# A change to a kernel

A Trainium2 kernel in raw Bass. Each change is traced through the code before it is run; then its result is given, and at the end why.

## The inputs

From the reference program:

~~~python
kernel_name = 'mk_pixart_seq_d4_seqx_r8_3824c5'
~~~

The reference program's inputs, by name, type and shape:

~~~text
x: float32 [16, 256, 128]
cond_1024: float32 [16, 128]
ctx_1024: float32 [16, 1601, 128]
L0_xcond_W_mod: float32 [128, 768]
L0_xcond_b_mod: float32 [768]
L0_xcond_W_qkv: float32 [128, 384]
L0_xcond_b_qkv: float32 [384]
L0_xcond_W_proj: float32 [128, 128]
L0_xcond_b_proj: float32 [128]
L0_xcond_W_qc: float32 [128, 128]
L0_xcond_b_qc: float32 [128]
L0_xcond_W_kvc: float32 [128, 256]
L0_xcond_b_kvc: float32 [256]
L0_xcond_W_cproj: float32 [128, 128]
L0_xcond_b_cproj: float32 [128]
L0_xcond_W_mlp1: float32 [128, 512]
L0_xcond_b_mlp1: float32 [512]
L0_xcond_W_mlp2: float32 [512, 128]
L0_xcond_b_mlp2: float32 [128]
L1_xcond_ln_gamma: float32 [128]
L1_xcond_ln_beta: float32 [128]
L1_xcond_Wq: float32 [128, 128]
L1_xcond_Wk: float32 [128, 128]
L1_xcond_Wv: float32 [128, 128]
L1_xcond_router_W: float32 [384, 3]
L1_xcond_router_b: float32 [3]
L1_xcond_e_w1: float32 [3, 384, 256]
L1_xcond_e_b1: float32 [3, 256]
L1_xcond_e_w2: float32 [3, 256, 128]
L1_xcond_e_b2: float32 [3, 128]
L1_xcond_gate_w1: float32 [384, 128]
L1_xcond_gate_b1: float32 [128]
L1_xcond_gate_w2: float32 [128, 128]
L1_xcond_gate_b2: float32 [128]
L1_xcond_out_w: float32 [128, 128]
L1_xcond_out_b: float32 [128]
L2_xcond_Wq: float32 [128, 128]
L2_xcond_bq: float32 [128]
L2_xcond_Wkv: float32 [128, 256]
L2_xcond_bkv: float32 [256]
L2_xcond_Wp: float32 [128, 128]
L2_xcond_bp: float32 [128]
L2_xcond_Wss_q: float32 [128, 256]
L2_xcond_bss_q: float32 [256]
L2_xcond_Wss_kv: float32 [128, 256]
L2_xcond_bss_kv: float32 [256]
L3_xcond_adaln_w: float32 [128, 768]
L3_xcond_adaln_b: float32 [768]
L3_xcond_qkv_w: float32 [128, 384]
L3_xcond_qkv_b: float32 [384]
L3_xcond_sa_proj_w: float32 [128, 128]
L3_xcond_sa_proj_b: float32 [128]
L3_xcond_q_w: float32 [128, 128]
L3_xcond_q_b: float32 [128]
L3_xcond_kv_w: float32 [128, 256]
L3_xcond_kv_b: float32 [256]
L3_xcond_ca_proj_w: float32 [128, 128]
L3_xcond_ca_proj_b: float32 [128]
L3_xcond_fc1_w: float32 [128, 512]
L3_xcond_fc1_b: float32 [512]
L3_xcond_fc2_w: float32 [512, 128]
L3_xcond_fc2_b: float32 [128]
~~~

## The kernel

This version passes the check below. Parts that the changes do not touch are left out, as marked.

~~~python
from contextlib import ExitStack
from itertools import accumulate
import concourse.bass as bass
from concourse import mybir
F32 = mybir.dt.float32
BF16 = mybir.dt.bfloat16
I32 = mybir.dt.int32
ALU = mybir.AluOpType
ACT = mybir.ActivationFunctionType
AX = mybir.AxisListType
P = 128
B = 16
NQ = 256
QT = NQ // P
S = 1601
D = 128
# ... lines 17 to 30 left out
def after(b, per, k):
    return b * per + k + 1
def wait(eng, sem, value):
    if isinstance(value, int) and value < 1:
        return
    eng.wait_ge(sem, value)
def wait_apart(eng, sem, value, met):
    if isinstance(value, int):
        wait(eng, sem, value)
        return
    value = eng.snap(eng.to_reg(value))
    eng.wait_ge(*met)
    eng.wait_ge(sem, value)
class Semaphores:
# ... lines 45 to 48 left out
    def __call__(self, name):
        self.taken.append(self.nc.alloc_semaphore(name))
# ... lines 51 to 59 left out
    def __init__(self, name, keys, x_src, x_dst, wq, wk, wv, wo, bq, bk, bv, bo, eps, ctx=None, ctx_ln=None,
                 q_cols=None, k_cols=None, gate=None, mlp=None, after=None):
        self.name, self.keys, self.x_src, self.x_dst = name, keys, x_src, x_dst
# ... lines 63 to 70 left out
        self.mlp = mlp
        self.after = after
# ... lines 73 to 76 left out
    out, at = [], 0
# ... lines 78 to 82 left out
class Chain:
    def __init__(self, eng, sem, base):
        self.eng, self.sem, self.base, self.n = eng, sem, base, 0
    def __call__(self, ins):
        ins.then_inc(self.sem, 1)
        self.n += 1
    def join(self):
        self.eng.wait_ge(self.sem, self.base + self.n)
    def join_apart(self, met):
        wait_apart(self.eng, self.sem, self.base + self.n, met)
# ... lines 93 to 117 left out
    total, at, out = sum(weight), 0.0, []
    for it, w in zip(items, weight):
# ... lines 120 to 134 left out
        self.has_ctx = items[0][0].ctx is not None
# ... lines 136 to 145 left out
def body_plan(streams):
    marks = []
    macros = []
    for q in range(QUADS):
        for s in streams:
            full = s.keys // P
            for j in range(full // 2):
                macros.append((s, [("S", q, j, 0), ("S", q, j, 1)], [("V", q, 2 * j), ("V", q, 2 * j + 1)], None))
            if s.kt > full:
                macros.append((s, [("T", q)], [("V", q, s.kt - 1)], None))
        macros[-1] = macros[-1][:3] + (q,)
    main = []
    for m, (s, units, _, _) in enumerate(macros):
        main += [(s, 0, t) for t in units]
        prev, _, vals, ends = macros[m - 1]
        off = 0 if m else -1
        main += [(prev, off, t) for t in vals]
        if ends is not None:
            main += [(o, off, ("oev", ends)) for o in streams]
    marks += spread(main, 0.0, 1.0)
    for s in streams:
        ms, ws = [], []
        for p in range(PAIRS):
            for u, segs in enumerate(s.units):
                ms.append(("M", p, u))
                ws.append(110 + sum(width for _, _, width, _ in segs))
# ... lines 172 to 175 left out
        placed = spread([(s, 0, m) for m in ms[cut:]] + [(s, 1, m) for m in ms[:cut]], 0.0, 1.0, ws[cut:] + ws[:cut])
        marks += placed
        for pos, (_, off, m) in placed:
# ... lines 179 to 186 stand in the diff
        at(0.000, 1, "kq")
        at(0.700, 3, "ldx")
        at(0.720, 0, "ldr")
        at(0.080, 2, "ln")
        if s.has_ctx:
# ... lines 192 to 205 left out
            at(0.120, -1, "ot")
            at(0.160, -1, "proj")
            at(0.220, -1, "ln2")
# ... lines 209 to 215 stand in the diff
            at(0.310, 2, "q")
            at(0.400, 2, "k", 0)
            at(0.130, 1, "v", 0)
# ... lines 219 to 222 left out
            at(0.450, -1, "st")
    marks.sort(key=lambda m: m[0])
    return [t for _, t in marks]
def stage_list(streams):
# ... lines 227 to 230 left out
    for b in range(first, last + 1):
        for s, off, tok in plan:
            i = b + off + s.lead
            if 0 <= i < len(s.items):
# ... lines 235 to 241 stand in the diff
ACT_RING = ("S", "T", "xt", "q", "ctx", "k", "v", "Rt", "ot", "proj", "x2t", "h", "fc2")
def attention_phase(nc, nm, streams, cols_d, rows_d, ident_d):
    PROG = stage_list(streams)
    na, nd, ns, nv, no, out_before, values_before = {}, {}, {}, {}, {}, {}, {}
    for tok, s, i in PROG:
        if tok[0] in ACT_RING:
# ... lines 248 to 253 left out
        if tok[0] in ("S", "T"):
# ... lines 255 to 265 left out
        for spec, _ in s.items:
# ... lines 267 to 269 left out
        tok, key, i = unit
# ... lines 271 to 275 left out
    with Semaphores(nc) as sems, ExitStack() as ctx:
        def sb(name, shape, dt=F32):
            return ctx.enter_context(nc.sbuf_tensor(f"{nm}_{name}", shape, dt))
        def sem(name):
            return sems(f"{nm}_{name}")
# ... lines 281 to 284 left out
        ident, one = sb("ident", [P, P]), sb("one", [1, 1])
# ... lines 286 to 288 left out
        for j, spec in enumerate(specs):
# ... lines 290 to 300 left out
        for s in streams:
# ... lines 302 to 332 left out
            s.x_in, s.a_cols, s.c_in = sem(f"{m}_x_in"), sem(f"{m}_a_cols"), sem(f"{m}_c_in")
            s.ln_st, s.ln_p, s.x_ln = sem(f"{m}_ln_stats"), sem(f"{m}_ln_small"), sem(f"{m}_x_ln")
            s.c_st, s.c_p, s.c_ln = sem(f"{m}_ctx_stats"), sem(f"{m}_ctx_small"), sem(f"{m}_c_ln")
            s.q_r, s.q_mid, s.q_sp = sem(f"{m}_q_rest"), sem(f"{m}_q_mid"), sem(f"{m}_q_split")
            s.k_r, s.k_mid, s.k_sp = sem(f"{m}_k_rest"), sem(f"{m}_k_mid"), sem(f"{m}_k_split")
            s.q_st, s.k_st = sem(f"{m}_q_stacked"), sem(f"{m}_k_stacked")
            s.m_neg, s.m_bf, s.m_hl = sem(f"{m}_max_neg"), sem(f"{m}_max_bf"), sem(f"{m}_max_hi_lo")
            s.m_st = [sem(f"{m}_max_stacked0"), sem(f"{m}_max_stacked1")]
            s.d_den = sem(f"{m}_denominators")
            s.x_res, s.d_lin, s.d_x1 = sem(f"{m}_x_res"), sem(f"{m}_d_lin"), sem(f"{m}_d_x1")
            s.ln2_st, s.ln2_p, s.x_ln2 = sem(f"{m}_ln2_stats"), sem(f"{m}_ln2_small"), sem(f"{m}_x_ln2")
            s.g_p, s.g_e, s.g_h = sem(f"{m}_g_p"), sem(f"{m}_g_e"), sem(f"{m}_g_h")
            s.d_lin2, s.d_x2, s.x_out = sem(f"{m}_d_lin2"), sem(f"{m}_d_x2"), sem(f"{m}_x_out")
        consts, ones_set, biases = sem("consts"), sem("ones_set"), sem("biases")
        a_full, a_free = sem("act_ring_full"), sem("act_ring_free")
        d_full, d_free = sem("dve_ring_full"), sem("dve_ring_free")
        pv, o_ev = sem("values_done"), sem("out_moved")
# ... lines 350 to 354 left out
        def _(sp):
# ... lines 356 to 359 left out
            def rows(v):
# ... lines 361 to 375 left out
            for tok, s, i in PROG:
                k, (spec, n), w = tok[0], s.items[i], i % 2
                if k == "ldx":
# ... lines 379 to 383 left out
                    if spec.q_cols or spec.k_cols:
# ... lines 385 to 388 left out
                        sp.dma_start(s.acols[:], cols_d[n]).then_inc(s.a_cols, 16)
                elif k == "ldc":
# ... lines 391 to 393 left out
                    sp.dma_start(s.cin[:, 0:kt - 1, :], src[0:(kt - 1) * P, :].rearrange("(t p) d -> p t d", p=P)).then_inc(s.c_in, 16)
                    sp.dma_start(s.cin[0:s.last, kt - 1, :], src[(kt - 1) * P:s.keys, :]).then_inc(s.c_in, 16)
# ... lines 396 to 409 left out
                elif k == "mr":
                    half = tok[1]
                    sp.wait_ge(a_free, a_done(("Rt", half), s, i))
                    for par in range(2):
                        at = par * ROWS + MAX_ROW
                        sp.dma_start(s.qst[w][at:at + 2, 4 * half:4 * half + 4, :], s.mrow[half][par * 8:par * 8 + 8, :]).then_inc(s.m_st[half], 16)
                elif k == "ldr":
                    wait(sp, s.d_x1, i)
                    wait(sp, s.d_x2, s.mlp_to[i])
                    sp.dma_start(s.xres[:], spec.x_src[n].rearrange("(t p) d -> p t d", p=P)).then_inc(s.x_res, 16)
                    if spec.gate is not None:
                        sp.dma_start(s.gate[:], rows_d[n][spec.gate:spec.gate + 1, :].to_broadcast([P, D])).then_inc(s.x_res, 16)
                    if spec.mlp:
                        sp.dma_start(s.dcols[:], cols_d[n]).then_inc(s.x_res, 16)
                        sp.dma_start(s.dgate[:], rows_d[n][spec.mlp["gate"]:spec.mlp["gate"] + 1, :].to_broadcast([P, D])).then_inc(s.x_res, 16)
# ... lines 425 to 435 left out
        def _(dve):
# ... lines 437 to 465 left out
            for tok, s, i in PROG:
# ... lines 467 to 479 left out
                elif k == "Rn":
                    half = tok[1]
                    dve.wait_ge(d_free, nd[("M", 4 * half + 3, len(s.units) - 1), s.key, i, 1] + 1)
                    wait(dve, s.m_hl, 2 * (2 * i + half - 1))
                    dve.tensor_reduce(s.negm[half][:].rearrange("p t a b -> p (t a b)"), s.maxs[:, half].rearrange("p t a b c -> p (t a b) c"), AX.X, ALU.max,
                                      negate=True).then_inc(s.m_neg, 1)
                elif k == "ln":
                    dve.wait_ge(s.x_in, (i + 1) * 16)
                    wait(dve, s.x_ln, i * QT)
                    for t in range(QT):
                        dve.bn_stats(s.stats[:, t, :], s.xin[:, t, :]).then_inc(s.ln_st, 1)
# ... lines 491 to 493 left out
                elif k == "cs":
                    if tok[1] == 0:
                        dve.wait_ge(s.c_in, (i + 1) * 32)
                    for t in range(s.kt):
                        if t * 4 // s.kt == tok[1]:
                            rows = s.last if t == s.kt - 1 else P
                            dve.bn_stats(s.cstats[0:rows, t, :], s.cin[0:rows, t, :]).then_inc(s.c_st, 1)
                elif k == "ca":
# ... lines 502 to 504 left out
                    for t in range(s.kt):
                        rows = s.last if t == s.kt - 1 else P
                        dve.bn_aggr(s.cagg[0:rows, t, :], s.cstats[0:rows, t, :]).then_inc(s.c_st, 1)
                elif k == "o":
# ... lines 509 to 515 left out
                    dve.tensor_tensor(s.onr[:, qt, :].rearrange("p (h e) -> p h e", e=HD), src[:, :, 0:HD],
                                      s.rden[:, qt, :].unsqueeze(2).to_broadcast([P, H, HD]), ALU.mult).then_inc(d_free, 1)
                elif k == "ln2":
                    j = s.mlp_to[i]
                    dve.wait_ge(s.d_x1, i + 1)
                    wait(dve, s.x_ln2, j * QT)
                    for t in range(QT):
                        dve.bn_stats(s.st2[:, t, :], s.x1[:, t, :]).then_inc(s.ln2_st, 1)
# ... lines 524 to 530 stand in the diff
        @block.scalar
        def _(act):
            act.wait_ge(consts, 16 * N_CONSTS)
            act.wait_ge(biases, 3)
            for tok, s, i in PROG:
# ... lines 536 to 540 left out
                if k in ("S", "T"):
                    u = ns[tok, s.key, i]
                    rows = s.last if k == "T" else P
# ... lines 544 to 546 left out
                    act.activation(probs[u % RING_P][0:rows].rearrange("p a i q -> p (a i q)"), src[0:rows, :], ACT.Exp,
                                   scale=HD ** -0.5).then_inc(a_free, 1)
                elif k == "oev":
                    q = tok[1]
                    half = streams.index(s)
# ... lines 552 to 554 left out
                    act.activation(s.osb[:, q, :], obank[:, half * NQ:(half + 1) * NQ], ACT.Identity).then_inc(o_ev, 1)
                elif k == "xt":
                    act.wait_ge(a_full, N + 1)
                    if i:
                        act.wait_ge(a_full, a_done(("q",) if s.has_ctx else ("v", 0), s, i - 1))
                    if spec.q_cols:
                        act.wait_ge(s.a_cols, 16 * (s.cols_to[i] + 1))
                        act.activation(s.xmt[:], src[:, 0:NQ], ACT.Identity, bias=column(s.acols, spec.q_cols[1]),
                                       scale=column(s.acols, spec.q_cols[0])).then_inc(a_free, 1)
# ... lines 564 to 570 left out
                elif k == "ctx":
                    t0, cnt = s.groups[tok[1]]
# ... lines 573 to 577 left out
                    if spec.k_cols:
                        act.wait_ge(s.a_cols, 16 * (s.cols_to[i] + 1))
                        act.activation(dst, src[:, 0:width], ACT.Identity, bias=column(s.acols, spec.k_cols[1]),
                                       scale=column(s.acols, spec.k_cols[0])).then_inc(a_free, 1)
                    else:
                        act.activation(dst, src[:, 0:width], ACT.Identity).then_inc(a_free, 1)
                elif k == "k":
                    t0, cnt = s.groups[tok[1]]
# ... lines 586 to 591 left out
                elif k == "v":
                    t0, cnt = s.groups[tok[1]]
# ... lines 594 to 602 left out
                elif k == "Rt":
                    half = tok[1]
                    act.wait_ge(a_full, N + 1)
                    wait(act, s.m_st[half], i * 32)
                    act.activation(s.mrow[half][:], src[0:16, 0:NQ], ACT.Identity).then_inc(a_free, 1)
# ... lines 608 to 616 left out
                elif k == "x2t":
                    act.wait_ge(a_full, N + 1)
                    act.wait_ge(s.x_res, s.res_to[i + 1] * 16)
                    act.activation(s.x2t[:], src[:, 0:NQ], ACT.Identity, bias=column(s.dcols, spec.mlp["cols"][1]),
                                   scale=column(s.dcols, spec.mlp["cols"][0])).then_inc(a_free, 1)
# ... lines 622 to 635 left out
        def _(pool):
            pool.memset(mhalf[:], -0.5)
            for tok, s, i in PROG:
                k, (spec, n) = tok[0], s.items[i]
                w = spec.w
                if k == "ln":
                    pool.wait_ge(s.ln_st, 2 * QT * (i + 1))
                    pool.tensor_scalar(s.rs_v[:], s.agg[:, :, 1], spec.eps, None, ALU.add).then_inc(s.ln_p, 1)
                    pool.tensor_scalar(s.rs_m[:], s.agg[:, :, 0], -1.0, None, ALU.mult).then_inc(s.ln_p, 1)
                    pool.wait_ge(s.ln_p, 3 * i + 2)
                    pool.tensor_tensor(s.rs_y[:], s.rs_v[:], mhalf[:, 0:QT], ALU.pow).then_inc(s.ln_p, 1)
# ... lines 647 to 649 left out
                    for t in range(QT):
                        pool.tensor_scalar(s.xn[:, t, :], s.xin[:, t, :], s.rs_m[:, t:t + 1], s.rs_y[:, t:t + 1], ALU.add, ALU.mult).then_inc(s.x_ln, 1)
                elif k == "ca":
                    j = s.norm_to[i]
                    pool.wait_ge(s.c_st, 2 * s.kt * (j + 1))
                    pool.tensor_scalar(s.cs_v[:], s.cagg[:, :, 1], spec.ctx_ln, None, ALU.add).then_inc(s.c_p, 1)
                    pool.tensor_scalar(s.cs_m[:], s.cagg[:, :, 0], -1.0, None, ALU.mult).then_inc(s.c_p, 1)
# ... lines 657 to 659 left out
                    for t in range(s.kt):
                        rows = s.last if t == s.kt - 1 else P
                        pool.tensor_scalar(s.cin[0:rows, t, :], s.cin[0:rows, t, :], s.cs_m[0:rows, t:t + 1], s.cs_y[0:rows, t:t + 1],
                                           ALU.add, ALU.mult).then_inc(s.c_ln, 1)
# ... lines 664 to 670 left out
                elif k == "k":
                    t0, cnt = s.groups[tok[1]]
# ... lines 673 to 682 left out
                elif k == "Rn":
                    half = tok[1]
# ... lines 685 to 735 left out
        def _(pe):
# ... lines 737 to 744 left out
            for tok, s, i in PROG:
# ... lines 746 to 771 left out
                elif k == "V":
                    _, q, t = tok
                    tail = s.last < P and t == s.kt - 1
                    rows = s.last if tail else P
# ... lines 776 to 778 left out
                    half = streams.index(s)
# ... lines 780 to 802 left out
                elif k == "Rt":
                    half = tok[1]
# ... lines 805 to 816 left out
                elif k == "ctx":
                    t0, cnt = s.groups[tok[1]]
                    if not spec.ctx_ln:
                        pe.wait_ge(s.c_in, (i + 1) * 32)
                    for t in range(t0, t0 + cnt):
                        rows = s.last if t == s.kt - 1 else P
# ... lines 823 to 826 left out
                elif k == "k":
                    t0, cnt = s.groups[tok[1]]
# ... lines 829 to 834 left out
                elif k == "v":
                    t0, cnt = s.groups[tok[1]]
                    pe.wait_ge(a_free, a_done(("ctx", tok[1]) if s.has_ctx else ("xt",), s, i))
                    for t in range(t0, t0 + cnt):
                        rows = s.last if t == s.kt - 1 else P
# ... lines 840 to 875 left out
N_COLS = 19
N_ROWS = 5
ROUTER_ROW = 4
EXPERTS = 3
RH = 256
L0_COLS, L2_COLS, L3_COLS, L1_COLS = 0, 4, 8, 12
def modulation(nc, w, cols_d, rows_d, ident_d):
    with Semaphores(nc) as sems, ExitStack() as ctx:
        def sb(name, shape, dt=F32):
            return ctx.enter_context(nc.sbuf_tensor(f"mod_{name}", shape, dt))
        def sem(name):
            return sems(f"mod_{name}")
        ident = sb("ident", [P, P])
        cond = sb("cond", [B, D])
        half, tanh_, silu = sb("half", [B, D]), sb("tanh", [B, D]), sb("silu", [B, D])
# ... lines 891 to 895 left out
        we, be = sb("we", [P, EXPERTS, 2, D]), sb("be", [P, EXPERTS * 2])
# ... lines 897 to 900 left out
        cols, rows = sb("cols", [P, B, N_COLS]), sb("rows", [B, N_ROWS, D])
# ... lines 902 to 904 left out
        loaded, ready, made, turned, products, moved, out = (sem(n) for n in (
# ... lines 906 to 927 left out
        def _(sp):
# ... lines 929 to 931 left out
            sp.dma_start(cols_d.rearrange("b p c -> p b c"), cols[:]).then_inc(out, 16)
            sp.dma_start(rows_d, rows[:]).then_inc(out, 16)
            sp.wait_ge(out, 32)
        @block.scalar
        def _(act):
            act.wait_ge(loaded, 16 * len(loads))
            act.activation(half[:], cond[:], ACT.Copy, scale=0.5).then_inc(made, 1)
            act.wait_ge(made, 1)
            act.activation(tanh_[:], half[:], ACT.Tanh).then_inc(made, 1)
        @block.vector
        def _(dve):
            dve.memset(ones[:], 1.0).then_inc(ready, 1)
            dve.memset(rows[:], 0.0).then_inc(ready, 1)
            dve.wait_ge(made, 2)
            dve.scalar_tensor_tensor(out=silu[:], in0=tanh_[:], scalar=1.0, in1=half[:], op0=ALU.add, op1=ALU.mult).then_inc(made, 1)
            dve.wait_ge(turned, 1)
            dve.tensor_copy(silu_t[:], tbank[:, 0:B])
            dve.tensor_copy(cond_t[:], tbank[:, B:2 * B]).then_inc(turned, 1)
            dve.wait_ge(products, 1)
            for c, (_, bias, _, op, by) in enumerate(columns):
                dve.tensor_scalar(cols[:, :, c], cbank[:, c * B:(c + 1) * B], bias, by, ALU.add, op).then_inc(moved, 1)
            dve.wait_ge(products, 2)
            dve.wait_ge(ready, 2)
            for i in range(2):
                dve.tensor_copy(rows[:, 2 * i:2 * i + 2, :], rbank[i][0:B, 0:2 * D].rearrange("b (c n) -> b c n", n=D)).then_inc(moved, 1)
            dve.tensor_copy(rows[:, ROUTER_ROW, 0:EXPERTS], rbank[0][0:B, 2 * D:2 * D + EXPERTS]).then_inc(moved, 1)
        @block.tensor
        def _(pe):
            pe.wait_ge(loaded, 16 * len(loads))
            pe.wait_ge(ready, 1)
            pe.wait_ge(made, 3)
            pe.transpose(tbank[:, 0:B], silu[:], ident[0:B, 0:B])
            pe.transpose(tbank[:, B:2 * B], cond[:], ident[0:B, 0:B]).then_inc(turned, 1)
# ... lines 965 to 976 left out
def expert_layer(nc, w, x_src, x_dst, ctx_d, cols_d, rows_d, ident_d, nb):
    KEYS, KT = S, -(-S // P)
    LAST = KEYS - (KT - 1) * P
    CH = chunks_of(KEYS, 512)
    NCH = len(CH)
    TG = [(g, min(4, KT - g)) for g in range(0, KT, 4)]
    EPS = 1e-5
    FRONT = ["xt", "q", "qk", "c0", "c1", "c2", "c3"] + [f"p{qt}{g}" for qt in range(QT) for g in range(len(TG))] + ["pc", "ev"]
    BACK = ["r", "h0", "h1", "h2", "g1", "e0", "e1", "g2", "rt", "o"]
    UF, UB = len(FRONT), len(BACK)
    F_AT = {k: i for i, k in enumerate(FRONT)}
    B_AT = {k: i for i, k in enumerate(BACK)}
    FRONT_ORDER = ["ln", "xt", "q", "qk", "c0", "c1", "c2", "c3", "s0", "s1"] + [k for k in FRONT if k[0] == "p" and k != "pc"] + ["pc", "ev"]
    marks = [((i + 0.5) / len(FRONT_ORDER), ("F", k)) for i, k in enumerate(FRONT_ORDER)]
    marks += [((i + 0.4) / len(BACK), ("B", k)) for i, k in enumerate(BACK)]
    SCHED = [st for _, st in sorted(marks)]
    with Semaphores(nc) as sems, ExitStack() as ctx:
        def sb(name, shape, dt=F32):
            return ctx.enter_context(nc.sbuf_tensor(f"moe_{name}", shape, dt))
        def sem(name):
            return sems(f"moe_{name}")
        def bank(name):
            return ctx.enter_context(nc.psum_tensor(f"moe_bank_{name}", [P, 512], F32))
        ident = sb("ident", [P, P])
        wq, wk, wkt, wv = (sb(n, [P, D]) for n in ("wq", "wk", "wkt", "wv"))
        gam, bet = sb("gam", [P, 1]), sb("bet", [P, 1])
        ew1, ew2 = sb("ew1", [P, EXPERTS, 2, RH]), sb("ew2", [P, EXPERTS, 2, D])
        gw1, gw2, ow = sb("gw1", [P, 2, D]), sb("gw2", [P, D]), sb("ow", [P, D])
# ... lines 1005 to 1011 stand in the diff
        st, ag = sb("st", [P, QT, 6]), sb("ag", [P, QT, 2])
        rs_v, rs_y, rs_t = sb("rs_v", [P, QT]), sb("rs_y", [P, QT]), sb("rs_t", [P, QT])
        xn = sb("xn", [P, QT, D])
        nxt = [sb(f"nxt{i}", [P, NQ]) for i in range(2)]
        evt = [sb(f"evt{i}", [P, NQ]) for i in range(2)]
        q, qk = sb("q", [P, NQ]), sb("qk", [P, NQ])
        ct = sb("ct", [P, KEYS])
# ... lines 1019 to 1025 stand in the diff
        lx, rp = sb("lx", [P, QT, EXPERTS]), sb("rp", [P, QT, EXPERTS])
        hz, ht = sb("hz", [P, 2, NQ]), sb("ht", [P, 2, NQ])
        hh = sb("hh", [P, EXPERTS, 2, NQ])
# ... lines 1029 to 1031 left out
        g2t, g2 = sb("g2t", [P, QT, D]), sb("g2", [P, QT, D])
        y, xo = sb("y", [P, QT, D]), sb("xo", [P, QT, D])
        sbank = [bank(f"s{i}") for i in range(4)]
# ... lines 1035 to 1041 stand in the diff
        s_full, s_max, s_neg, s_exp, s_sum, s_rec, s_norm = (sem(n) for n in ("s_full", "s_max", "s_neg", "s_exp", "s_sum", "s_rec", "s_norm"))
        r_dve, r_exp = sem("r_dve"), sem("r_exp")
        h_tanh, h_out, r_acc, g_out, x_sum, x_out = (sem(n) for n in ("h_tanh", "h_out", "r_acc", "g_out", "x_sum", "x_out"))
        block = ctx.enter_context(nc.Block())
        consts_list = [(ident[:], ident_d, False), (wq[:], w["wq"], False), (wk[:], w["wk"], False), (wv[:], w["wv"], False),
                       (gam[:], w["gamma"].rearrange("(c p) -> p c", p=P), True), (bet[:], w["beta"].rearrange("(c p) -> p c", p=P), True),
                       (gw1[:], w["gate_w1"][0:2 * D].rearrange("(c p) n -> p c n", p=P), False), (gw2[:], w["gate_w2"], False),
                       (ow[:], w["out_w"], False), (rw[:], w["router_w"][0:2 * D].rearrange("(c p) n -> p c n", p=P), False),
                       (eb2[:], w["e_b2"].rearrange("(o e) n -> o e n", o=1), False), (gb2[:], w["gate_b2"].rearrange("(o n) -> o n", o=1), False),
                       (ob[:], w["out_b"].rearrange("(o n) -> o n", o=1), False)]
# ... lines 1052 to 1058 stand in the diff
        ACCS = EXPERTS - 1
        R_PER = 5
        def f_done(n, i):
# ... lines 1062 to 1064 left out
        def bank_free(eng, done, n, i, per):
            if i >= 2:
                sem_, value = done(n, i - 2)
            else:
# ... lines 1069 to 1089 stand in the diff
            wait(eng, f_full, after(n, UF, i))
            wait(eng, f_full, after(n - 1, UF, F_AT["pc"]))
            full = cnt if t0 + cnt < KT else cnt - 1
            src = fbank[i % 2][:].rearrange("p (t q) -> p t q", q=P)
            if full:
                ins = copy(pt[:, t0:t0 + full, qt, :], src[:, 0:full])
            if full < cnt:
                ins = copy(pt[0:LAST, KT - 1, qt, :], src[0:LAST, full])
            ins.then_inc(f_done(n, i)[0], 1)
        @block.sync
# ... lines 1100 to 1110 stand in the diff
                sp.dma_start(cin[:, 0:KT - 1, :], src[0:(KT - 1) * P, :].rearrange("(t p) d -> p t d", p=P)).then_inc(c_in, 16)
                sp.dma_start(cin[0:LAST, KT - 1, :], src[(KT - 1) * P:KEYS, :]).then_inc(c_in, 16)
# ... lines 1113 to 1130 stand in the diff
            dve.memset(ones[:], 1.0).then_inc(ready, 1)
            dve.wait_ge(wk_turned, 1)
# ... lines 1133 to 1143 stand in the diff
                    link.join()
# ... lines 1145 to 1151 stand in the diff
                    wait(dve, f_full, after(n, UF, i))
                    wait(dve, s_full, n * QT * NCH)
                    dve.tensor_copy(ct[:, t0 * P:t0 * P + width], fbank[i % 2][:, 0:width]).then_inc(f_done(n, i)[0], 1)
                elif k in ("s0", "s1"):
                    qt = int(k[1])
                    wait(dve, s_exp, after(n - 1, QT * NCH, QT * NCH - 1))
                    for c, (at, width) in enumerate(CH):
                        wait(dve, s_full, after(n, QT * NCH, qt * NCH + c))
                        dve.tensor_reduce(mx[:, qt, c:c + 1], sbank[c][:, 0:width], AX.X, ALU.max).then_inc(s_max, 1)
                    dve.wait_ge(s_max, after(n, QT * (NCH + 1), qt * (NCH + 1) + NCH - 1))
                    dve.tensor_reduce(nm[:, qt:qt + 1], mx[:, qt, :], AX.X, ALU.max, negate=True).then_inc(s_max, 1)
                    dve.wait_ge(s_max, after(n, QT * (NCH + 1), qt * (NCH + 1) + NCH))
                    dve.tensor_scalar(nm[:, qt:qt + 1], nm[:, qt:qt + 1], D ** -0.5, None, ALU.mult).then_inc(s_neg, 1)
# ... lines 1165 to 1172 stand in the diff
                i = B_AT[k]
                src = gbank[i % 2]
# ... lines 1175 to 1180 stand in the diff
                                            rrow[w][:].unsqueeze(1).to_broadcast([P, QT, EXPERTS]), ALU.add)
                    ins.then_inc(freed, 1)
                    dve.wait_ge(*b_done(d, i))
                    link(dve.tensor_reduce(lm[:], lg[:], AX.X, ALU.max))
                    link.join()
                    link(dve.tensor_tensor(lx[:], lg[:], lm[:].unsqueeze(2).to_broadcast([P, QT, EXPERTS]), ALU.subtract))
                    link.join()
                    dve.wait_ge(r_exp, d + 1)
                    link(dve.reduce_sum(ls[:], le[:], AX.X))
                    link.join()
                    link(dve.reciprocal(ls[:], ls[:]))
                    link.join()
                    link(dve.tensor_tensor(rp[:], le[:], ls[:].unsqueeze(2).to_broadcast([P, QT, EXPERTS]), ALU.mult))
                    link.join()
                elif k in ("h0", "h1", "h2", "g1"):
                    h = {"h0": 0, "h1": 1, "h2": 2, "g1": 3}[k]
                    dve.wait_ge(h_tanh, after(d, 4, h))
                    if k == "g1":
                        wait(dve, b_full, after(d - 1, UB, B_AT["g2"]))
                        dve.scalar_tensor_tensor(out=g1[:], in0=gt[:], scalar=1.0, in1=gz[:], op0=ALU.add, op1=ALU.mult).then_inc(h_out, 1)
                    else:
                        wait(dve, b_full, after(d - 1, UB, B_AT["e1"]))
                        dve.scalar_tensor_tensor(out=hh[:, h].rearrange("p c n -> p (c n)"), in0=ht[:].rearrange("p c n -> p (c n)"), scalar=1.0,
                                                 in1=hz[:].rearrange("p c n -> p (c n)"), op0=ALU.add, op1=ALU.mult).then_inc(h_out, 1)
                elif k in ("e0", "e1"):
# ... lines 1206 to 1209 left out
                    for e in range(EXPERTS):
# ... lines 1211 to 1221 left out
                        ins.then_inc(freed if e == EXPERTS - 1 else r_acc, 1)
                elif k == "g2":
                    dve.wait_ge(*b_done(d, i))
                    wait(dve, x_sum, d)
                    dve.tensor_scalar(g2[:], g2t[:], 0.5, 0.5, ALU.mult, ALU.add).then_inc(g_out, 1)
                elif k == "o":
                    wait(dve, b_full, after(d, UB, i))
                    dve.wait_ge(g_out, d + 1)
                    wait(dve, x_sum, d)
                    dve.tensor_tensor(y[:], src[:, 0:QT * D].rearrange("p (t d) -> p t d", d=D), g2[:], ALU.mult).then_inc(freed, 1)
            walk(dve, front, back)
        @block.scalar
        def _(act):
# ... lines 1235 to 1237 left out
            def front(k, n, w):
                if k in F_AT:
                    i = F_AT[k]
                    src, freed = fbank[i % 2], f_done(n, i)[0]
                if k == "xt":
                    wait(act, f_full, after(n, UF, i))
                    wait(act, x_sum, n - 1)
                    act.activation(nxt[w][:], src[:, 0:NQ], ACT.Identity, bias=bet[:], scale=gam[:]).then_inc(freed, 1)
                elif k in ("q", "qk", "pc"):
                    wait(act, f_full, after(n, UF, i))
                    reader = {"q": after(n - 1, UF, F_AT["qk"]), "pc": after(n - 1, UF, F_AT["ev"])}
                    if k in reader:
                        wait(act, f_full, reader[k])
                    else:
                        wait(act, s_full, n * QT * NCH)
                    copy({"q": q, "qk": qk, "pc": pct}[k][:], src[:, 0:NQ]).then_inc(freed, 1)
                elif k == "ev":
                    wait(act, f_full, after(n, UF, i))
                    wait(act, x_sum, n - 1)
                    copy(evt[w][:], src[:, 0:NQ]).then_inc(freed, 1)
                elif k in ("c0", "c2"):
                    t0, cnt = TG[int(k[1])]
                    wait(act, f_full, after(n, UF, i))
                    wait(act, s_full, n * QT * NCH)
                    copy(ct[:, t0 * P:(t0 + cnt) * P], src[:, 0:cnt * P]).then_inc(freed, 1)
# ... lines 1263 to 1269 stand in the diff
                elif k[0] == "p" and int(k[2]) % 2 == 0:
                    move_probs(act, copy, k, n)
            def back(k, d, w):
                i = B_AT[k]
                src, freed = gbank[i % 2], b_done(d, i)[0]
                if k == "r":
                    act.wait_ge(r_dve, d * R_PER + 2)
# ... lines 1277 to 1282 stand in the diff
                        act.activation(gz[:], src[:, 0:NQ], ACT.Identity, bias=column(acols[w], L1_COLS + 6), scale=0.5).then_inc(freed, 1)
                        act.wait_ge(*b_done(d, i))
                        act.activation(gt[:], gz[:], ACT.Tanh).then_inc(h_tanh, 1)
                    else:
                        for c in range(2):
                            ins = act.activation(hz[:, c, :], src[:, c * NQ:(c + 1) * NQ], ACT.Identity, bias=column(acols[w], L1_COLS + 2 * h + c), scale=0.5)
                        ins.then_inc(freed, 1)
                        act.wait_ge(*b_done(d, i))
                        act.activation(ht[:], hz[:], ACT.Tanh).then_inc(h_tanh, 1)
                elif k == "g2":
                    wait(act, b_full, after(d, UB, i))
                    wait(act, g_out, d)
                    act.activation(g2t[:].rearrange("p t d -> p (t d)"), src[:, 0:QT * D], ACT.Tanh, scale=0.5).then_inc(freed, 1)
                elif k == "rt":
                    wait(act, b_full, after(d, UB, i))
                    wait(act, b_full, after(d - 1, UB, B_AT["o"]))
                    copy(rtt[:], src[:, 0:NQ]).then_inc(freed, 1)
            walk(act, front, back)
# ... lines 1301 to 1317 stand in the diff
            pe.wait_ge(consts, 16 * len(consts_list))
            pe.wait_ge(ready, 1)
            pe.transpose(gbank[0][:, 0:P], wk[:], ident[:]).then_inc(wk_turned, 1)
            pe.wait_ge(wk_turned, 2)
            def front(k, n, w):
                if k == "ln":
                    return
                if k in ("s0", "s1"):
                    qt = int(k[1])
                    wait(pe, *f_done(n, F_AT["qk"]))
                    for i in (F_AT["c2"], F_AT["c3"]):
                        wait(pe, *f_done(n, i))
                    for c, (at, width) in enumerate(CH):
# ... lines 1331 to 1333 left out
                i = F_AT[k]
                dst = fbank[i % 2]
                bank_free(pe, f_done, n, i, UF)
                if k == "xt":
                    wait(pe, x_ln, (n + 1) * QT)
                    for t in range(QT):
                        ins = pe.transpose(dst[:, t * P:(t + 1) * P], xn[:, t, :], ident[:])
                elif k == "q":
                    wait(pe, *f_done(n, F_AT["xt"]))
                    ins = pe.matmul(dst[:, 0:NQ], wq[:], nxt[w][:], start=True, stop=True)
                elif k == "qk":
                    wait(pe, *f_done(n, F_AT["q"]))
                    ins = pe.matmul(dst[:, 0:NQ], wkt[:], q[:], start=True, stop=True)
                elif k[0] == "c":
                    t0, cnt = TG[int(k[1])]
                    wait(pe, c_in, (n + 1) * 32)
                    for t in range(t0, t0 + cnt):
                        rows = LAST if t == KT - 1 else P
                        ins = pe.transpose(dst[:, (t - t0) * P:(t - t0) * P + rows], cin[0:rows, t, :], ident[0:rows, 0:rows])
                elif k == "pc":
                    for j in range(F_AT["pc"] - 2, F_AT["pc"]):
                        wait(pe, *f_done(n, j))
                    for t in range(KT):
                        rows = LAST if t == KT - 1 else P
                        ins = pe.matmul(dst[:, 0:NQ], cin[0:rows, t, :], pt[0:rows, t].rearrange("p t q -> p (t q)"), start=(t == 0), stop=(t == KT - 1))
                elif k == "ev":
                    wait(pe, *f_done(n, F_AT["pc"]))
                    ins = pe.matmul(dst[:, 0:NQ], wv[:], pct[:], start=True, stop=True)
                else:
                    qt, g = int(k[1]), int(k[2])
                    t0, cnt = TG[g]
# ... lines 1365 to 1371 stand in the diff
                dst = gbank[i % 2]
                bank_free(pe, b_done, d, i, UB)
                if k == "r":
                    wait(pe, *f_done(d, F_AT["ev"]))
                    for t in range(QT):
                        for c, src in enumerate((nxt[w], evt[w])):
                            ins = pe.matmul(dst[:, t * EXPERTS:(t + 1) * EXPERTS], src[:, t * P:(t + 1) * P], rw[:, c, :], start=(c == 0), stop=(c == 1))
                elif k in ("h0", "h1", "h2"):
                    e = int(k[1])
                    for r in range(2):
                        for c, src in enumerate((nxt[w], evt[w])):
                            ins = pe.matmul(dst[:, r * NQ:(r + 1) * NQ], ew1[:, e, c, r * P:(r + 1) * P], src[:], start=(c == 0), stop=(c == 1))
                elif k == "g1":
                    for c, src in enumerate((nxt[w], evt[w])):
                        ins = pe.matmul(dst[:, 0:NQ], gw1[:, c, :], src[:], start=(c == 0), stop=(c == 1))
                elif k in ("e0", "e1"):
                    qt = int(k[1])
                    wait(pe, h_out, after(d, 4, 2))
                    for e in range(EXPERTS):
                        for r in range(2):
                            pe.matmul(dst[:, e * D:(e + 1) * D], hh[:, e, r, qt * P:(qt + 1) * P], ew2[:, e, r, :], start=(r == 0), stop=False)
                        ins = pe.matmul(dst[:, e * D:(e + 1) * D], ones[:], eb2[0:1, e, :], start=False, stop=True)
                elif k == "g2":
                    wait(pe, h_out, after(d, 4, 3))
                    for t in range(QT):
                        pe.matmul(dst[:, t * D:(t + 1) * D], g1[:, t * P:(t + 1) * P], gw2[:], start=True, stop=False)
                        ins = pe.matmul(dst[:, t * D:(t + 1) * D], ones[:], gb2[:], start=False, stop=True)
                elif k == "rt":
                    for key in ("e0", "e1"):
                        wait(pe, *b_done(d, B_AT[key]))
                    for t in range(QT):
                        ins = pe.transpose(dst[:, t * P:(t + 1) * P], rt[:, t, :], ident[:])
                elif k == "o":
                    wait(pe, *b_done(d, B_AT["rt"]))
                    for t in range(QT):
                        pe.matmul(dst[:, t * D:(t + 1) * D], rtt[:, t * P:(t + 1) * P], ow[:], start=True, stop=False)
                        ins = pe.matmul(dst[:, t * D:(t + 1) * D], ones[:], ob[:], start=False, stop=True)
                ins.then_inc(b_full, 1)
            walk(pe, front, back)
def layers(nc, a, out):
    def scratch(name, shape):
        return nc.dram_tensor(name, shape, F32, kind="Internal").ap()
    cols, rows = scratch("cond_cols", (B, P, N_COLS)), scratch("cond_rows", (B, N_ROWS, D))
    xs = [scratch(f"x_after_{i}", (B, NQ, D)) for i in range(5)]
    ident = a["ident"]
# ... lines 1417 to 1423 left out
    def own(prefix, name, x_src, x_dst, qkv, qkv_b, wo, bo, first_col, gate, after=None):
# ... lines 1425 to 1428 left out
    def cross(prefix, name, x_src, x_dst, q, q_b, kv, kv_b, wo, bo, eps, ctx_ln, q_cols, k_cols, mlp, after=None):
# ... lines 1430 to 1464 left out
~~~

## The check

Each version is built for the chip and then run in the instruction-level simulator with its race detector on. The run must end, and the outputs must be finite and agree with the reference within bounds. A version can fail by a data race, a semaphore race, a deadlock, NaN or inf, wrong values, a read of memory that it has not written, or a refusal by the build. The simulator fills memory that was never written with NaN and refuses most reads of bytes that still belong to an earlier tile.

## Change 1, to the kernel above

~~~diff
--- before.py
+++ after.py
@@ -179,8 +179,9 @@
             if m[2] == len(s.units) - 1 and m[1] in (3, 7):
                 half = m[1] // 4
                 marks.append((pos + 0.001, (s, off, ("Rn", half))))
-                marks.append((pos + 0.040, (s, off, ("Rt", half))))
-                marks.append((pos + 0.041, (s, off, ("mr", half))))
+                lag = 0.040 if s.has_ctx else 0.100 if half == 0 else 0.160
+                marks.append((pos + lag, (s, off, ("Rt", half))))
+                marks.append((pos + lag + 0.001, (s, off, ("mr", half))))
     for s in streams:
         def at(pos, off, *tok):
             marks.append((pos, (s, off, tok)))
@@ -209,7 +210,8 @@
             at(0.290, -1, "x2t")
             at(0.325, -1, "h")
             at(0.420, -1, "tanh")
-            at(0.480, -1, "fc2")
+            at(0.480, -1, "gm")
+            at(0.540, -1, "fc2")
             at(0.600, -1, "st")
         else:
             at(0.240, 2, "xt")
@@ -235,7 +237,7 @@
                 spec = s.items[i][0]
                 if tok[0] in ("cs", "ca") and not spec.ctx_ln:
                     continue
-                if tok[0] in ("ln2", "x2t", "h", "tanh", "fc2") and not spec.mlp:
+                if tok[0] in ("ln2", "x2t", "h", "tanh", "gm", "fc2") and not spec.mlp:
                     continue
                 out.append((tok, s, i))
     return out
@@ -524,7 +526,7 @@
                     dve.wait_ge(s.ln2_st, 2 * QT * j + QT)
                     for t in range(QT):
                         dve.bn_aggr(s.ag2[:, t, :], s.st2[:, t, :]).then_inc(s.ln2_st, 1)
-                elif k == "fc2":
+                elif k == "gm":
                     dve.wait_ge(s.g_e, s.mlp_to[i] + 1)
                     hg = s.hg[:].rearrange("p c n -> p (c n)")
                     dve.scalar_tensor_tensor(out=hg, in0=hg, scalar=1.0, in1=s.z[:].rearrange("p c n -> p (c n)"), op0=ALU.add, op1=ALU.mult).then_inc(s.g_h, 1)
@@ -1005,7 +1007,7 @@
         rw = sb("rw", [P, 2, EXPERTS])
         eb2, gb2, ob = sb("eb2", [1, EXPERTS, D]), sb("gb2", [1, D]), sb("ob", [1, D])
         ones = sb("ones", [1, P])
-        xin = [sb(f"xin{i}", [P, QT, D]) for i in range(2)]
+        xin = [sb(f"xin{i}", [P, QT, D]) for i in range(3)]
         cin = sb("cin", [P, KT, D])
         acols = [sb(f"acols{i}", [P, N_COLS]) for i in range(2)]
         rrow = [sb(f"rrow{i}", [P, EXPERTS]) for i in range(2)]
@@ -1019,7 +1021,7 @@
         mx, nm = sb("mx", [P, QT, NCH]), sb("nm", [P, QT])
         pr = [sb(f"pr{i}", [P, KEYS]) for i in range(QT)]
         sums, tot, rec = sb("sums", [P, QT, NCH]), sb("tot", [P, QT]), sb("rec", [P, QT])
-        prn = [sb(f"prn{i}", [P, KEYS]) for i in range(QT)]
+        diag = [sb(f"diag{i}", [P, P]) for i in range(QT)]
         pt = sb("pt", [P, KT, QT, P])
         pct = sb("pct", [P, NQ])
         lg, lm, le, ls = sb("lg", [P, QT, EXPERTS]), sb("lm", [P, QT]), sb("le", [P, QT, EXPERTS]), sb("ls", [P, QT])
@@ -1035,7 +1037,7 @@
         fbank = [bank(f"f{i}") for i in range(2)]
         gbank = [bank(f"g{i}") for i in range(2)]
         consts, ready, wk_turned = sem("consts"), sem("ready"), sem("wk_turned")
-        x_in, c_in = [sem("x_in0"), sem("x_in1")], sem("c_in")
+        x_in, cols_in, c_in = sem("x_in"), [sem("cols_in0"), sem("cols_in1")], sem("c_in")
         ln_dve, x_ln = sem("ln_dve"), sem("x_ln")
         f_full, f_free = sem("front_full"), [sem("front_free0"), sem("front_free1")]
         b_full, b_free = sem("back_full"), [sem("back_free0"), sem("back_free1")]
@@ -1052,7 +1054,7 @@
         for e in range(EXPERTS):
             consts_list.append((ew1[:, e], w["e_w1"][e, 0:2 * D].rearrange("(c p) n -> p c n", p=P), False))
             consts_list.append((ew2[:, e], w["e_w2"][e].rearrange("(c p) n -> p c n", p=P), False))
-        X_LOADS = 3 * 16
+        COL_LOADS = 2 * 16
         LN_PER = 2 * QT + RSQRT_LINKS
         F_USES = [(UF + 1) // 2, UF // 2]
         B_USES = [(UB + 1) // 2, UB // 2]
@@ -1069,21 +1071,18 @@
                 sem_, value = done(n - 1, max(k for k in range(per) if k % 2 == i % 2))
             wait(eng, sem_, value)
         def walk(eng, front, back):
-            def body(b, w, has_next):
-                for kind, k in SCHED:
-                    if kind == "F" and has_next:
-                        front(k, b + 1, 1 - w)
-                    elif kind == "B":
-                        back(k, b, w)
             for kind, k in SCHED:
                 if kind == "F":
                     front(k, 0, 0)
-            body(0, 0, True)
-            if nb > 2:
-                for i in range((nb - 2) // 2):
-                    body(i * 2 + 1, 1, True)
-                    body(i * 2 + 2, 0, True)
-            body(nb - 1, 1, False)
+            front("ln", 1, 1)
+            for b in range(nb):
+                for at, (kind, k) in enumerate(SCHED):
+                    if kind == "F" and k != "ln" and b + 1 < nb:
+                        front(k, b + 1, (b + 1) % 2)
+                    elif kind == "B":
+                        back(k, b, b % 2)
+                    if at == len(SCHED) // 2 and b + 2 < nb:
+                        front("ln", b + 2, b % 2)
         def move_probs(eng, copy, k, n):
             qt, g = int(k[1]), int(k[2])
             i, (t0, cnt) = F_AT[k], TG[g]
@@ -1100,11 +1099,15 @@
         def _(sp):
             for dst, src, slow in consts_list:
                 sp.dma_start(dst, src, allow_slow_non_contiguous=slow).then_inc(consts, 16)
-            def load_x(n, w):
+            def load_x(n):
+                if n < nb:
+                    wait(sp, x_sum, n - 2)
+                    sp.dma_start(xin[n % 3][:], x_src[n].rearrange("(t p) d -> p t d", p=P)).then_inc(x_in, 16)
+            def load_cols(n):
+                w = n % 2
                 wait(sp, x_sum, n - 1)
-                sp.dma_start(xin[w][:], x_src[n].rearrange("(t p) d -> p t d", p=P)).then_inc(x_in[w], 16)
-                sp.dma_start(acols[w][:], cols_d[n]).then_inc(x_in[w], 16)
-                sp.dma_start(rrow[w][:], rows_d[n][ROUTER_ROW:ROUTER_ROW + 1, 0:EXPERTS].to_broadcast([P, EXPERTS])).then_inc(x_in[w], 16)
+                sp.dma_start(acols[w][:], cols_d[n]).then_inc(cols_in[w], 16)
+                sp.dma_start(rrow[w][:], rows_d[n][ROUTER_ROW:ROUTER_ROW + 1, 0:EXPERTS].to_broadcast([P, EXPERTS])).then_inc(cols_in[w], 16)
             def load_c(n):
                 wait(sp, f_full, after(n - 1, UF, F_AT["pc"]))
                 src = ctx_d[n]
@@ -1113,18 +1116,16 @@
             def store(d):
                 wait(sp, x_sum, d + 1)
                 sp.dma_start(x_dst[d].rearrange("(t p) d -> p t d", p=P), xo[:]).then_inc(x_out, 16)
-            load_x(0, 0)
+            load_x(0)
             load_c(0)
-            load_x(1, 1)
-            load_c(1)
-            store(0)
-            if nb > 2:
-                for i in range((nb - 2) // 2):
-                    for k, w in ((2, 0), (3, 1)):
-                        load_x(i * 2 + k, w)
-                        load_c(i * 2 + k)
-                        store(i * 2 + k - 1)
-            store(nb - 1)
+            load_x(1)
+            load_cols(0)
+            for n in range(nb):
+                load_x(n + 2)
+                if n + 1 < nb:
+                    load_cols(n + 1)
+                    load_c(n + 1)
+                store(n)
             sp.wait_ge(x_out, 16 * nb)
         @block.vector
         def _(dve):
@@ -1133,11 +1134,11 @@
             dve.tensor_copy(wkt[:], gbank[0][:, 0:P]).then_inc(wk_turned, 1)
             def front(k, n, w):
                 if k == "ln":
-                    dve.wait_ge(x_in[w], (n - w) * (X_LOADS // 2) + X_LOADS)
+                    dve.wait_ge(x_in, (n + 1) * 16)
                     wait(dve, x_ln, n * QT)
                     link = Chain(dve, ln_dve, n * LN_PER)
                     for t in range(QT):
-                        link(dve.bn_stats(st[:, t, :], xin[w][:, t, :]))
+                        link(dve.bn_stats(st[:, t, :], xin[n % 3][:, t, :]))
                     link.join_apart((ready, 1))
                     for t in range(QT):
                         link(dve.bn_aggr(ag[:, t, :], st[:, t, :]))
@@ -1145,7 +1146,7 @@
                     rsqrt(dve, link, ag[:, :, 1], rs_v[:], rs_y[:], rs_t[:], EPS)
                     wait(dve, f_full, after(n - 1, UF, F_AT["xt"]))
                     for t in range(QT):
-                        dve.tensor_scalar(xn[:, t, :], xin[w][:, t, :], ag[:, t, 0:1], rs_y[:, t:t + 1], ALU.subtract, ALU.mult).then_inc(x_ln, 1)
+                        dve.tensor_scalar(xn[:, t, :], xin[n % 3][:, t, :], ag[:, t, 0:1], rs_y[:, t:t + 1], ALU.subtract, ALU.mult).then_inc(x_ln, 1)
                 elif k in ("c1", "c3"):
                     i, (t0, cnt) = F_AT[k], TG[int(k[1])]
                     width = min(KEYS, (t0 + cnt) * P) - t0 * P
@@ -1165,8 +1166,10 @@
                     dve.wait_ge(s_exp, after(n, QT * NCH, qt * NCH + NCH - 1))
                     dve.reduce_sum(tot[:, qt:qt + 1], sums[:, qt, :], AX.X).then_inc(s_sum, 1)
                     dve.wait_ge(s_sum, after(n, QT, qt))
-                    wait(dve, s_norm, after(n - 1, QT, qt))
                     dve.reciprocal(rec[:, qt:qt + 1], tot[:, qt:qt + 1]).then_inc(s_rec, 1)
+                    dve.wait_ge(s_rec, after(n, QT, qt))
+                    wait(dve, f_full, after(n - 1, UF, F_AT[f"p{qt}{len(TG) - 1}"]))
+                    dve.tensor_scalar(diag[qt][:], ident[:], rec[:, qt:qt + 1], None, ALU.mult).then_inc(s_norm, 1)
                 elif k[0] == "p" and k != "pc" and int(k[2]) % 2:
                     move_probs(dve, dve.tensor_copy, k, n)
             def back(k, d, w):
@@ -1175,6 +1178,7 @@
                 freed = b_done(d, i)[0]
                 if k == "r":
                     link = Chain(dve, r_dve, d * R_PER)
+                    dve.wait_ge(cols_in[w], (d // 2 + 1) * COL_LOADS)
                     wait(dve, b_full, after(d, UB, i))
                     wait(dve, *b_done(d - 1, B_AT["e1"]))
                     ins = dve.tensor_tensor(lg[:], src[:, 0:QT * EXPERTS].rearrange("p (t e) -> p t e", e=EXPERTS),
@@ -1263,7 +1267,7 @@
                 elif k in ("s0", "s1"):
                     qt = int(k[1])
                     wait(act, s_neg, after(n, QT, qt))
-                    wait(act, s_norm, after(n - 1, QT, qt))
+                    wait(act, f_full, after(n - 1, UF, F_AT[f"p{qt}{len(TG) - 1}"]))
                     for c, (at, width) in enumerate(CH):
                         act.activation(pr[qt][:, at:at + width], sbank[c][:, 0:width], ACT.Exp, bias=nm[:, qt:qt + 1], scale=D ** -0.5,
                                        accum_out=sums[:, qt, c:c + 1]).then_inc(s_exp, 1)
@@ -1277,6 +1281,7 @@
                     act.activation(le[:], lx[:], ACT.Exp).then_inc(r_exp, 1)
                 elif k in ("h0", "h1", "h2", "g1"):
                     h = {"h0": 0, "h1": 1, "h2": 2, "g1": 3}[k]
+                    act.wait_ge(cols_in[w], (d // 2 + 1) * COL_LOADS)
                     wait(act, b_full, after(d, UB, i))
                     wait(act, h_out, after(d, 4, h - 1))
                     if k == "g1":
@@ -1301,17 +1306,13 @@
         @block.gpsimd
         def _(pool):
             def front(k, n, w):
-                if k in ("s0", "s1"):
-                    qt = int(k[1])
-                    pool.wait_ge(s_rec, after(n, QT, qt))
-                    wait_apart(pool, f_full, after(n - 1, UF, F_AT[f"p{qt}{len(TG) - 1}"]), (ready, 1))
-                    pool.tensor_scalar(prn[qt][:], pr[qt][:], rec[:, qt:qt + 1], None, ALU.mult).then_inc(s_norm, 1)
+                return
             def back(k, d, w):
                 if k == "o":
                     i = B_AT[k]
                     pool.wait_ge(*b_done(d, i))
                     wait(pool, x_out, 16 * d)
-                    pool.tensor_tensor(xo[:], y[:], xin[w][:], ALU.add).then_inc(x_sum, 1)
+                    pool.tensor_tensor(xo[:], y[:], xin[d % 3][:], ALU.add).then_inc(x_sum, 1)
             walk(pool, front, back)
         @block.tensor
         def _(pe):
@@ -1365,7 +1366,7 @@
                     wait(pe, s_norm, after(n, QT, qt))
                     for t in range(t0, t0 + cnt):
                         rows = LAST if t == KT - 1 else P
-                        ins = pe.transpose(dst[0:rows, (t - t0) * P:(t - t0 + 1) * P], prn[qt][:, t * P:t * P + rows], ident[:])
+                        ins = pe.matmul(dst[0:rows, (t - t0) * P:(t - t0 + 1) * P], pr[qt][:, t * P:t * P + rows], diag[qt][:], start=True, stop=True)
                 ins.then_inc(f_full, 1)
             def back(k, d, w):
                 i = B_AT[k]
~~~

### Trace

1. The diff, hunk by hunk.
- `body_plan`: `Rt`/`mr` marks move to lags 0.040, 0.100 or 0.160.
- A `gm` token at 0.480, `fc2` moved to 0.540; filter list gains `gm`; the DVE branch `fc2` becomes `gm`.
- `xin` goes from 2 to 3 buffers.
- `prn` (2 x KEYS floats) is replaced by `diag` (2 x 128 floats).
- `x_in` becomes one semaphore; `cols_in` is a pair by parity; `X_LOADS` becomes `COL_LOADS = 32`.
- `walk` unrolls; `ln` runs one batch further ahead.
- SP: `load_x` split from `load_cols`, with a new issue order.
- DVE `ln` waits on `x_in`, reads `xin[n % 3]`; `s0/s1` build `diag`; `r` waits `cols_in[w]`.
- ACT `s0/s1` waits `f_full`; `h*`/`g1` wait `cols_in[w]`.
- Pool loses the `prn` product; adds `xin[d % 3]`.
- PE `p*` becomes a matmul of `pr` with `diag`.

2. Attention marks. `gm` sits at the old `fc2` position with the same offset, so in the list DVE's `g_h` product comes before PE's `fc2` token. DVE issue order for that work is unchanged, and the `fc2` ring token only comes later. The `Rt` lag shifts relative to the first `S` that reads the max rows; the cut that fixes M positions is on left-out lines, so this remains undecided and no fault follows from it.

3. Space. `xin` adds 1 KiB per partition (2 x 128 floats). `prn` frees 2 x 6404 bytes, `diag` takes 2 x 512. The total shrinks.

4. `walk`, sizes: S = 1601 gives KT = 13, TG = 4, UF = 7 + 8 + 2 = 17, UB = 10; FRONT_ORDER has 20 entries and SCHED has 30. `ln` for b+2 is placed after index 15. First trips: all of front 0, then `ln` 1, then body 0 with fronts of batch 1 except `ln`, and `ln` 2 halfway. Last: for b = nb-1 neither front nor `ln` runs. Each `ln` n appears exactly once: 0, 1, then 2..nb-1.

5. Is `xn` overwritten early? `ln` 2 waits `after(1, 17, F_AT["xt"])` = 18 before its `tensor_scalar`. PE issues `xt` 1 near the head of body 0, before the midpoint. The wait is both sufficient and reachable. `xt` 1 itself needs `x_ln` >= 4, given by `ln` 1 ahead of body 0.

6. Does SP deadlock? Iteration n issues `load_x(n + 2)` on `x_sum >= n`, `load_cols(n + 1)` on `x_sum >= n`, `load_c(n + 1)` on pc of n, `store(n)` on `x_sum >= n + 1`. `ln` b+2 in body b needs the load gated by `x_sum >= b`, which body b-1 gives. For b = 0 there is no gate. pc of n is in body n-1. No cycle appears; at the end `load_x` tests `n < nb`.

7. `xin` reuse: batch 3 writes `xin[0]` after `wait(sp, x_sum, 1)`, so Pool's add of batch 0 is over, and `ln` 0 lies earlier on that same dependency chain. The memory reuse is ordered. For batch n the gate n-2 covers batch n-3.

8. `cols_in`: parity 0 receives 2 DMAs (32) for batch 0, and batch 2's two wait `x_sum >= 1`. DVE and ACT readers of batch 0 wait (0 + 1) * 32, the full count, before batch 0's sum. Batch 2 waits 64. Only one batch's pair is in flight per semaphore. This closes.

9. `x_in`, traced the same way. SP issues `load_x(0)`: `wait(sp, x_sum, -2)` returns at once. `load_c(0)` waits `after(-1, 17, 15)` = -1, returns at once. `load_x(1)` waits -1, returns at once. `load_cols(0)` waits -1, returns. In loop trip n = 0, `load_x(2)` waits `x_sum` 0, also returns at once. Three DMAs, to `xin[0]`, `xin[1]` and `xin[2]`, all carry `.then_inc(x_in, 16)` with nothing between them.

10. Does DVE's `x_in >= 16` mean that batch 0 has landed? The semaphore can total 48 with three independent transfers contributing. The Trainium skill's DMA page says that completion is not FIFO per issuing engine, and that when two DMAs in flight share one semaphore, a wait for 16·(k+1) can pass before DMA k has landed because DMA k+1's increments fill the count. So `dve.wait_ge(x_in, 16)` in `ln` 0 can be met by increments of loads 1 or 2 while `xin[0]` is partly unwritten. The same queue does not cure it.

11. Later trips. `load_x(3)` is gated by `x_sum >= 1`, while load 2 may still be pending because that sum of batch 0 does not depend on `ln` 2: the window remains open. A middle trip, n = 5: `load_x(5)` is issued on `x_sum >= 3`. Batch 2's sum implies load 2 landed, but loads 3 and 4 need not have by that edge alone. The former parity pair, each with a wait for its batch's whole 48 and the next same-parity load gated on a sum, had no such overlap; step 9 shows that the new form has lost it.

12. `diag`. `reciprocal` bumps `s_rec`, DVE waits for it, then waits `f_full` on the last `p{qt}3` of n-1 before overwriting `diag[qt]`. The removed `s_norm` wait protected `rec`; now DVE's `s_exp` wait leads through ACT's `f_full` wait and PE's `s_norm` wait to the old `diag` write. Closed.

13. PE reads `pr[qt]` after `s_norm`, which follows all four `s_exp` of that qt. ACT rewrites `pr` only after `f_full` of the last p. out[k, q] = pr[q, k] * rec[q], the normalised transpose. Both operands are fp32 in SBUF with 128 partitions; each group starts and stops in its own columns, up to 4 x 128 = 512 in one bank. Legal and arithmetically right. Pool's old SBUF product leaves no semaphore without a producer: `s_norm` now comes from DVE.

14. Weighing. Space, deadlock and values close on the printed lines. The `x_in` sharing is structural: it exists at the first `ln`, irrespective of timing. The consequent stale read of `xin[0]` is another view of the same fault, but the ambiguous wait itself is met first. The forecast is a semaphore race on `x_in`; the doubt is whether the detector counts same-queue DMA increments as ordered.

Verdict before the run: it fails with a semaphore race (chance of passing: 17 in 100).

### Result

The version failed with a semaphore race.

~~~text
SemaphoreRace: DVE (I-30824) waits for semaphore $103 moe_x_in >= 16, which can be met by SP (I-30663) (incremented it to 16) and also by SP (I-30669) (incremented it to 48): on hardware the wait may pass after either.
~~~

## Trying a fix

Steps 9 to 11 found this: `ln` 0 on DVE (I-30824) waits for `moe_x_in >= 16`, while ungated SP loads reach 16 (I-30663) and 48 (I-30669). Each `xin` buffer needs its own semaphore; `cols_in` and `c_in` already wait for full counts before reuse.

~~~diff
--- before.py
+++ after.py
@@ -1038,5 +1038,5 @@
         gbank = [bank(f"g{i}") for i in range(2)]
         consts, ready, wk_turned = sem("consts"), sem("ready"), sem("wk_turned")
-        x_in, cols_in, c_in = sem("x_in"), [sem("cols_in0"), sem("cols_in1")], sem("c_in")
+        x_in, cols_in, c_in = [sem(f"x_in{i}") for i in range(3)], [sem("cols_in0"), sem("cols_in1")], sem("c_in")
         ln_dve, x_ln = sem("ln_dve"), sem("x_ln")
         f_full, f_free = sem("front_full"), [sem("front_free0"), sem("front_free1")]
@@ -1103,5 +1103,5 @@
                 if n < nb:
                     wait(sp, x_sum, n - 2)
-                    sp.dma_start(xin[n % 3][:], x_src[n].rearrange("(t p) d -> p t d", p=P)).then_inc(x_in, 16)
+                    sp.dma_start(xin[n % 3][:], x_src[n].rearrange("(t p) d -> p t d", p=P)).then_inc(x_in[n % 3], 16)
             def load_cols(n):
                 w = n % 2
@@ -1135,5 +1135,5 @@
             def front(k, n, w):
                 if k == "ln":
-                    dve.wait_ge(x_in, (n + 1) * 16)
+                    dve.wait_ge(x_in[n % 3], (n // 3 + 1) * 16)
                     wait(dve, x_ln, n * QT)
                     link = Chain(dve, ln_dve, n * LN_PER)
~~~

Load n now counts only on `x_in[n % 3]`, and its `x_sum >= n - 2` gate follows batch n-3's sum, hence the `ln` wait for load n-3. The count n // 3 + 1 equals the loads made there. Space and order stay unchanged, with two more semaphores. The remaining risk is a fault hidden until now, in later batches or in the attention lags that step 2 left undecided. Chance of passing: 86 in 100.

The patched version passed the check.

With three semaphores the check reports no race and the values agree; the patched version was not run on a chip. The patch cures the fault and adds no wait: the third `xin` buffer and the earlier `ln` stay, for two more semaphores. The doubts about later batches and the attention lags produced no failure. One correction: "Steps 9 to 11 found this" takes in step 11, whose later windows are closed.

## Why change 1 failed

The rule that decides the case is on the Trainium skill's DMA page: completion is not FIFO per issuing engine, and DMAs in flight that share a semaphore can fill each other's count. Before the change a parity pair protected these lines, each wait taking its batch's whole 48 and each next load of that parity waiting for `x_sum`. A chip could be harmed too: `bn_stats` could read stale partitions of `xin[0]`, as the page reports for one test program on trn2.

The trace in hindsight. Step 9 found the three ungated loads and step 10 decided the case.

Step 11 is false in "the window remains open" and in "loads 3 and 4 need not have". In body b, DVE passes the `x_in` wait of `ln` b+2 before its own `o`, and Pool's `x_sum` needs that `o`. So in the failing version `x_sum >= 1` implies count 48, with loads 0 to 2 landed, and `x_sum >= 3` implies count 80, with loads 3 and 4 landed. The overlap is confined to loads 0, 1 and 2.

Step 9's "with nothing between them" holds of waits only: the DMAs of `load_c(0)` and `load_cols(0)` lie between, as the step itself lists.

Step 1's "`walk` unrolls" is inexact: the old `walk` also used a Python `range` and was already unrolled, and the change restructures it and runs `ln` one batch further ahead. Step 2 rested partly on left-out lines; the patched version passed with its marks unchanged. The failing run settles step 14's doubt: issue on one queue does not order the increments for the detector.

To carry over. When a prefetch is deepened or per-buffer DMA semaphores are merged into one, count, for each wait, the loads that can be in flight before it is met. If two or more of them share a semaphore, a wait for a partial total does not show which one landed.
